# A change to a kernel

A Trainium2 kernel in raw Bass. Each change is traced through the code before it is run; then its result is given, and at the end why.

## The inputs

From the reference program:

~~~python
kernel_name = 'mk_vit_tower_d2_tok_img256_r4_578780'
~~~

The reference program's inputs, by name, type and shape:

~~~text
x: float32 [4, 1, 1024, 64]
L0_tok_d_gamma_batched: float32 [1024, 1024]
L0_tok_Wq: float32 [64, 64]
L0_tok_bq: float32 [64]
L0_tok_Wk: float32 [64, 64]
L0_tok_bk: float32 [64]
L0_tok_Wv: float32 [64, 64]
L0_tok_bv: float32 [64]
L0_tok_Wo: float32 [64, 64]
L0_tok_bo: float32 [64]
L0_tok_prelu_a: float32 []
L0_attn_ln_gamma: float32 [64]
L0_attn_ln_beta: float32 [64]
L0_attn_Wq: float32 [64, 64]
L0_attn_bq: float32 [64]
L0_attn_Wk: float32 [64, 64]
L0_attn_bk: float32 [64]
L0_attn_Wv: float32 [64, 64]
L0_attn_bv: float32 [64]
L0_attn_Wpos: float32 [64, 64]
L0_attn_u_bias: float32 [4, 16]
L0_attn_v_bias: float32 [4, 16]
L0_attn_Wout: float32 [64, 64]
L0_attn_bout: float32 [64]
L0_ffn_ln1_w: float32 [64]
L0_ffn_ln2_w: float32 [64]
L0_ffn_wq: float32 [64, 64]
L0_ffn_wk: float32 [32, 64]
L0_ffn_wv: float32 [32, 64]
L0_ffn_wo: float32 [64, 64]
L0_ffn_router_w: float32 [8, 64]
L0_ffn_w1: float32 [8, 170, 64]
L0_ffn_w2: float32 [8, 64, 170]
L0_ffn_w3: float32 [8, 170, 64]
L1_attn_W: float32 [64, 64]
L1_attn_b: float32 [64]
L1_ffn_Wg: float32 [64, 8]
L1_ffn_bg: float32 [8]
L1_ffn_W1: float32 [8, 64, 256]
L1_ffn_b1: float32 [8, 256]
L1_ffn_W2: float32 [8, 256, 64]
L1_ffn_b2: float32 [8, 64]
~~~

## The kernel

This version passes the check below. Parts that the changes do not touch are left out, as marked.

~~~python
from contextlib import ExitStack
import numpy as np
import concourse.bass as bass
from concourse import mybir
from concourse.alu_op_type import AluOpType as ALU
F32 = mybir.dt.float32
F32R = mybir.dt.float32r
BF16 = mybir.dt.bfloat16
F16 = mybir.dt.float16
I32 = mybir.dt.int32
U32 = mybir.dt.uint32
ACT = mybir.ActivationFunctionType
X = mybir.AxisListType.X
P = 128
B, T, D = 4, 1024, 64
NC = T // P
HALF = 512
H, DH = 4, 16
E = 8
# ... lines 20 to 22 left out
GH = 256
NG = E * GH // P
TOPK = 64
DUP = D // DH
PREP = 3
# ... lines 28 to 36 left out
EXPONENTS = [-0.5, -0.5, 0.5]
POWERS = [(1, 0), (2, 0), (1, 0), (2, 1), (1, 2), (1, 0)]
# ... lines 39 to 47 stand in the diff
        views[name] = tensor[:, at:at + width]
        at += width
# ... lines 50 to 71 left out
def build(nc, t, out):
    with ExitStack() as ctx:
        def sb(name, shape, dt=F32):
            return ctx.enter_context(nc.sbuf_tensor(name, shape, dt))
        sems = {}
        def sem(name):
            if name not in sems:
                sems[name] = ctx.enter_context(nc.semaphore(name))
            return sems[name]
# ... lines 81 to 83 left out
        ident, parts, prelu, b1e = (view[n] for n in ("identity", "parts", "prelu", "b1"))
# ... lines 85 to 88 left out
        projections = sb("projections_sb", [D + 1, sum(w for _, w in PROJECTIONS)])
        view = parts_of(projections, PROJECTIONS)
# ... lines 91 to 99 stand in the diff
        m_lo = region[0:D, LO].rearrange("p (w q n) -> p w q n", w=2, q=NQ)
        m_hi = region[:, HI][:, 0:2 * NQ * P].rearrange("p (w q n) -> p w q n", w=2, q=NQ)
        m_down = region[:, HI][:, 2 * NQ * P:3 * NQ * P].rearrange("p (q n) -> p q n", q=NQ)
        e_lo = region[0:D, 0:NG * P].rearrange("p (q n) -> p q n", q=NG)
# ... lines 104 to 106 left out
        kept = {n: nc.dram_tensor(f"kept_{n}", shape, F32, kind="Internal").ap() for n, shape in
                (("m_lo", (D, 2 * NQ * P)), ("m_hi", (P, 3 * NQ * P)), ("e_lo", (D, NG * P)), ("e_hi", (P, 2 * NG * P)))}
        exponents = sb("exponents", [P, len(EXPONENTS), NC])
# ... lines 110 to 117 stand in the diff
        area = sb("area", [P, 6 * T + 8])
        assert nc.sbuf_base == base + 4 * (6 * T + 8)
        def at(name, offset, shape, dt=F32R):
            return nc.alloc_sbuf_tensor_at(name, shape, dt, offset=base + 4 * offset)
        q1 = at("q1", 0, [P, 2, T + 1])
        q2 = at("q2", 2 * T + 8, [P, 2, T])
        q2_late = at("q2_late", 4 * T + 8, [P, 2, T])
# ... lines 125 to 128 left out
        assert nc.sbuf_base == rounded_at + 8 * HALF
        probs = sb("probs", [P, 2, 4, T])
        probsT_at = -(-nc.sbuf_base // 32) * 32
        probsT = sb("probsT", [P, 2, SPLIT, HALF], F32R)
# ... lines 133 to 147 stand in the diff
        cosb = sb("cosb", [P, 2, T])
        work = sb("work", [P, T])
# ... lines 150 to 168 left out
        S = [ctx.enter_context(nc.psum_tensor(f"scores{i}", [P, T], F32)) for i in range(2)]
        R = [ctx.enter_context(nc.psum_tensor(f"ring{i}", [P, HALF], F32)) for i in range(2)]
        C = [ctx.enter_context(nc.psum_tensor(f"context{i}", [P, HALF], F32)) for i in range(2)]
        def f(ap):
            return ap.bitcast(F32)
# ... lines 174 to 176 left out
        def load_gate(load):
            by_tile = t["gateT"].rearrange("(c p) t -> p c t", p=P)
            load(gate_a[:], by_tile[:, 0:6, :])
            load(cosb[:], by_tile[:, 6:8, :])
        a_q_hi, a_q_lo, a_keys = (stack_a[:, k * T:(k + 1) * T] for k in range(3))
        rounded_wide = rounded[:].rearrange("p a t -> p (a t)")
# ... lines 183 to 189 stand in the diff
        raw_down = raw[:, 2 * NQ * P:2 * NQ * P + NQ * D]
        raw_e = raw[:, 2 * NQ * P + NQ * D:2 * NQ * P + NQ * D + NG * P]
        raw_e_down = work[:]
        e_hi_made = big[:, 6 * T:6 * T + NG * P].bitcast(F32R)
# ... lines 194 to 199 left out
        below = [work[:], nc.alloc_sbuf_tensor_at("below", [P, T], F32, offset=rounded_at)[:]]
# ... lines 201 to 206 left out
        def half(j):
            return slice(j * HALF, (j + 1) * HALF)
# ... lines 209 to 212 left out
        def over_features(ap):
            return ap.rearrange("p (c o) -> p c o", o=1).to_broadcast([P, NC, D])
# ... lines 215 to 221 stand in the diff
            def _(pool):
                for n, (where, value) in enumerate(fills):
                    if n:
                        pool.wait_ge(zeroed, n)
                    nc.gpsimd.memset(where, value).then_inc(zeroed, 1)
# ... lines 227 to 232 left out
            def loader(engine, signal, count):
                def load(dst, src):
                    count[0] += 1
                    engine.dma_start(dst, src).then_inc(signal, 16)
                return load
            @block.sync
            def _(sp):
                load = loader(sp, sem("weights_loaded"), n_weights)
                load(raw[:, 0:2 * NQ * P + NQ * D + NG * P], t["experts_up"])
                load(raw_e_down, t["experts_down"])
                load = loader(sp, loaded, n_loads)
# ... lines 244 to 257 left out
                sp.dma_start(cosb[:], by_tile[:, 6:8, :]).then_inc(sem("first_gate"), 16)
                sp.wait_ge(sem("first_gate"), 32)
# ... lines 260 to 267 stand in the diff
                for dst, src, _ in up_parts:
                    nc.scalar.activation(dst, src, ACT.Copy).then_inc(sem("weights_hi"), 1)
# ... lines 270 to 275 left out
            def _(dve):
                for i, (hi, src, lo) in enumerate(up_parts):
                    dve.wait_ge(sem("weights_hi"), i + 1)
                    nc.vector.tensor_tensor(lo, src[0:D, :], f(hi[0:D, :]), ALU.subtract).then_inc(sem("weights_lo"), 1)
                for i, (dst, src) in enumerate(down_parts):
                    hi, lo = both_halves(dst)
# ... lines 282 to 285 left out
                n = [0]
                def step(ins):
# ... lines 288 to 304 stand in the diff
                    if k < 2:
                        src = wqk_raw[:, 0:D].rearrange("m (g t d) -> m t g d", g=2, t=2)[:, k]
                    else:
                        src = wqk_raw[:, D:D + 2 * DH].rearrange("m (g d) -> m g d", g=2)
                    src = src.rearrange("m g (o d) -> m g o d", o=1)
                    out_ = qk_c[:, k].rearrange("m x (g k d) -> m x g k d", g=2, k=DUP)
                    for x, d0, s0, w in ((0, 0, 0, DH), (1, 0, DH // 2, DH // 2), (1, DH // 2, 0, DH // 2)):
                        step(nc.vector.tensor_copy(out_[:, x, :, :, d0:d0 + w],
# ... lines 313 to 319 stand in the diff
                    step(nc.vector.tensor_copy(hi[:], pe_raw[:, i, :]))
                    for b in range(2):
# ... lines 322 to 335 stand in the diff
                self.name, self.groups, self.causal = name, groups, causal
# ... lines 337 to 349 left out
            def wait_slot(self, eng, k):
# ... lines 351 to 353 left out
                if kind == "T":
                    eng.wait_ge(self.s("lo"), self.t_at[(x, j)] + 1)
# ... lines 356 to 364 left out
            def bank(self, *step):
# ... lines 366 to 368 left out
            def tensor(self, pe, scores, values, fix=None, prepare=None, make_values=None, after_scores=None):
                for kind, x, j in self.steps:
                    if after_scores and (kind, x, j) == ("T", 0, 0):
                        after_scores()
                    if kind == "P":
                        self.wait_wide(pe, self.turn[(kind, x, j)])
                        prepare(x, j, self.bank(kind, x, j)).then_inc(self.s("prep"), 1)
                    elif kind == "S":
                        self.wait_wide(pe, self.turn[(kind, x, j)])
                        ins = scores(x)
                        if fix is None:
                            ins.then_inc(self.s("scores"), 1)
# ... lines 381 to 385 left out
                    elif kind == "T":
# ... lines 387 to 390 left out
                        for a in range(w // P, 4):
                            ins = nc.tensor.transpose(R[k % 2][:, chunk(a)], probs[:, x % 2, a, chunk(j)], ident[:])
# ... lines 393 to 420 left out
        AB = Attend("B", 2 * H, prep=True)
        AC = Attend("C", 2 * H, causal=True)
        AD = Attend("D", 2)
        lasting = set(sems) | {"stored"}
        with nc.Fori(0, B) as seq:
            with nc.Block() as block:
                @block.sync
                def _(sp):
# ... lines 429 to 432 left out
                    for hh in range(H):
                        b = hh % 2
                        copy = lambda dst, src: sp.dma_start(f(dst), f(src)).then_inc(sem("B_copied"), 16)
# ... lines 436 to 463 left out
                def _(pool):
                    def hidden_lo(name, rounds):
                        for n in range(rounds):
# ... lines 467 to 471 left out
                            nc.gpsimd.tensor_tensor(probsT[:, 1, n % SPLIT, :], hidden[:, n % 3, :],
                                                    f(probsT[:, 0, n % SPLIT, :]), ALU.subtract)\
                                .then_inc(sem(f"{name}_lo"), 1)
                    for n, (k, p) in enumerate(POWERS):
                        pool.wait_ge(sem("power_base"), n + 1)
                        nc.gpsimd.tensor_tensor(roots[:, 0:k], bases[:, 0:k], exponents[:, p:p + k], ALU.pow)\
                            .then_inc(sem("powered"), 1)
                        if n == 0:
                            for i, pad in enumerate((f(q1[:, :, T:T + 1]), f(q2_late[0:D, :, T - 1:T]))):
                                if i:
                                    pool.wait_ge(sem("padded"), i)
                                nc.gpsimd.memset(pad, 0.0).then_inc(sem("padded"), 1)
                        if n == 0:
                            turned = sem("B_prep_pool")
                            for hh in range(H):
                                pool.wait_ge(sem("B_prep_dve"), 4 * hh + 2)
# ... lines 488 to 490 left out
                                nc.gpsimd.tensor_tensor(work[:], cosb[:, 0, :], cosb[:, 1, :], ALU.add).then_inc(turned, 1)
                                pool.wait_ge(turned, 2 * hh + 1)
                                pool.wait_ge(sem("B_prep_act"), 3 * hh + 2)
                                nc.gpsimd.tensor_tensor(q1[D:P, hh % 2, 0:T], work[D:P, :], f(rounded_wide[D:P, :]), ALU.subtract)\
                                    .then_inc(turned, 1)
                        if n == SEARCH_POWER:
                            for m in range(BY_VECTOR, NC):
                                pool.wait_ge(sem("D_signs"), (NC - BY_VECTOR) * (COUNTS - 1) + m - BY_VECTOR + 1)
                                if m > BY_VECTOR:
# ... lines 500 to 502 left out
                        for name, power, rounds in (("M", SWIGLU_POWER, 2 * NQ), ("E", len(POWERS) - 1, 2 * NG)):
                            if n == power:
                                if name == "E":
                                    pool.wait_ge(sem("D_products"), AD.n_products())
                                pool.wait_ge(sem("powered"), n + 1)
# ... lines 508 to 511 left out
                def _(pe):
                    mm = nc.tensor.matmul
                    def project(dst, w, src, k, done):
                        for j in range(2):
                            ins = mm(dst(j), w, src[0:k, half(j)], start=True, stop=True)
                        ins.then_inc(done, 1)
                    def by_token(dst, src, w, k, n, done):
                        for c in range(NC):
                            ins = mm(dst[:, c * n:(c + 1) * n], src[0:k, chunk(c)], w, start=True, stop=True)
                        ins.then_inc(done, 1)
                    def up(bank, lo, hi, j):
                        mm(bank, hi, x_stack[:, half(j)], start=True, stop=False)
                        return mm(bank, lo, x_stack[0:D, half(j)], start=False, stop=True)
                    def turn(src, done):
                        for c in range(NC):
                            ins = nc.tensor.transpose(S[0][0:D, chunk(c)], src[:, c, :], ident[:])
                        ins.then_inc(done, 1)
                    def normalise(x):
                        pe.wait_ge(sem(f"{x}_recip"), 1)
                        for i in range(NC):
                            ins = nc.tensor.transpose(S[0][0:D, chunk(i)], work[:, i * D:(i + 1) * D], ident[:])
                        ins.then_inc(sem(f"{x}_spread"), 1)
                    project(lambda j: S[0][:, half(j)], tok_w["q"][:], fm, D + 1, sem("A_q"))
                    project(lambda j: S[1][:, half(j)], tok_w["k"][:], fm, D + 1, sem("A_k"))
                    by_token(R[0], fm, tok_w["v"][:], D + 1, D, sem("A_v"))
                    pe.wait_ge(sem("A_q_hi"), 1)
                    pe.wait_ge(sem("A_split"), 2)
                    for s in range(NC + 1):
                        if s < NC:
                            if s >= 2:
                                pe.wait_ge(sem("A_gated"), s - 1)
                            for j in range(2):
                                mm(S[s % 2][:, half(j)], a_keys[:, chunk(s)], a_q_hi[:, half(j)],
                                   start=True, stop=False)
                                ins = mm(S[s % 2][:, half(j)], a_keys[:, chunk(s)], a_q_lo[:, half(j)],
                                         start=False, stop=True)
                            ins.then_inc(sem("A_scores"), 1)
                        if s >= 1:
# ... lines 550 to 552 left out
                            for j in range(2):
                                ins = mm(C[j][0:D, :], v_tok[:, s - 1, :], probs[:, 0, (s - 1) % 2, half(j)],
                                         start=(s == 1), stop=(s == NC))
                            ins.then_inc(sem("A_products"), 1)
                    pe.wait_ge(sem("A_mix_copied"), 2)
# ... lines 558 to 568 stand in the diff
                           skip_group_check=True)
                        return mm(dst, q2_late[:, b, chunk(i)], k2_late[:, b, j0:j1], start=False, stop=True,
                                  skip_group_check=True)
                    def scores_b(n):
                        hh, i = n // NC, n % NC
                        b, bank = hh % 2, AB.bank("S", n, 0)
                        if i == 0:
                            pe.wait_ge(sem("B_prep_dve"), 4 * (hh + 1))
                            pe.wait_ge(sem("B_prep_act"), 3 * (hh + 1))
                            pe.wait_ge(sem("B_prep_pool"), 2 * (hh + 1))
                            pe.wait_ge(sem("B_copied"), 64 * (hh + 1))
                        if n == 0:
                            pe.wait_ge(sem("padded"), 2)
                        edge = (i + 1) * P
                        for j0, j1 in ((0, min(edge, HALF)), (HALF, edge)):
                            if j1 > j0:
                                mm(bank[:, j0:j1], q1[:, b, chunk(i)], k1[:, j0:j1], start=True, stop=False,
                                   skip_group_check=True)
                                mm(bank[:, j0:j1], q2[:, b, chunk(i)], k2[:, b, j0:j1], start=False, stop=True,
# ... lines 588 to 591 left out
                    def fix_b(n, bank):
# ... lines 593 to 595 left out
                        return mm(bank[:, 256:256 + j1 - i * P], q2[D:P, b, chunk(i)], k2[D:P, b, i * P:j1],
                                  start=True, stop=True, skip_group_check=True)
                    AB.tensor(pe, scores_b, lambda x, j: v_pad[:, j, x // 2, :], fix_b, prepare_b,
                              lambda: by_token(C[0], fm, wv_b[:], D + 1, D, sem("B_v")))
                    normalise("B")
                    pe.wait_ge(sem("B_context"), 2)
                    by_token(R[0], fm2, wout_b[:], D + 1, D, sem("B_out"))
                    pe.wait_ge(sem("normalised"), 2)
# ... lines 604 to 615 stand in the diff
                    by_token(C[0], fm, wv_c[:], D, 2 * DH, sem("C_v"))
                    for x in range(2):
# ... lines 618 to 632 left out
                    by_token(R[0], fm2, wo_c[:], D, D, sem("C_out"))
# ... lines 634 to 636 left out
                    by_token(R[0], fm, router[:], D, E, sem("M_logits"))
                    def spread_gates(name):
                        pe.wait_ge(sem(f"{name}_gates"), 1)
                        for c in range(NC):
                            ins = nc.tensor.transpose(C[c // 4][0:E, chunk(c % 4)], gates[:, c, :], ident[:])
                        ins.then_inc(sem(f"{name}_gates_turned"), 1)
# ... lines 643 to 654 left out
                    def sum_by_token(name):
                        for j in range(2):
                            pe.wait_ge(sem(f"{name}_summed"), j + 1)
                            for c in range(4 * j, 4 * j + 4):
                                ins = nc.tensor.transpose(S[0][:, c * D:(c + 1) * D], context_sum[:, chunk(c)], ident[0:D, 0:D])
                        ins.then_inc(sem(f"{name}_by_token"), 1)
# ... lines 661 to 688 left out
                    for c in range(NC):
                        ins = nc.tensor.transpose(S[0][:, chunk(c)], work[:, chunk(c)], ident[:])
# ... lines 691 to 697 left out
                    def scores_d(n):
                        for j in range(2):
                            mm(S[n % 2][:, half(j)], d_stack[:, chunk(n)], d_hi[:, half(j)], start=True, stop=False)
                            ins = mm(S[n % 2][:, half(j)], d_stack[:, chunk(n)], d_lo[:, half(j)],
# ... lines 702 to 705 left out
                    for c in range(NC):
                        ins = nc.tensor.transpose(S[0][:, c * D:(c + 1) * D], context_sum[:, chunk(c)], ident[0:D, 0:D])
# ... lines 708 to 735 left out
                def _(act):
                    fn = nc.scalar.activation
                    def copy(dst, src):
                        return fn(dst, src, ACT.Copy)
                    def softmax_of(att, width):
                        scored = []
                        def exponential():
                            if scored:
                                x = scored.pop()
                                g, a = x // 4, x % 4
                                act.wait_ge(att.s("max"), x + 1)
                                if g >= 2:
                                    act.wait_ge(att.s("turned"), att.t_until(g - 2))
                                w = width(x)
                                fn(probs[:, g % 2, a, 0:w], att.bank("S", x, 0)[:, 0:w], ACT.Exp, bias=nmax[:, x:x + 1],
                                   accum_out=rsum[:, x:x + 1])\
                                    .then_inc(att.s("probs"), 1)
# ... lines 753 to 769 left out
                    copy(a_q_hi, S[0][:]).then_inc(sem("A_q_hi"), 1)
                    act.wait_ge(sem("A_k"), 1)
                    copy(a_k_hi, S[1][:]).then_inc(sem("A_k_hi"), 1)
                    act.wait_ge(sem("A_v"), 1)
                    copy(toks(v_tok[:]), R[0][:]).then_inc(sem("A_v_copied"), 1)
                    act.wait_ge(sem("A_products"), NC)
                    for j in range(2):
                        copy(fm2[0:D, half(j)], C[j][0:D, :]).then_inc(sem("A_mix_copied"), 1)
# ... lines 778 to 783 stand in the diff
                            g = group(hh)
                            copy(v_pad[:, :, hh, hh * DH:(hh + 1) * DH], src[:, :, g * DH:(g + 1) * DH])\
                                .then_inc(sem(f"{x}_v_hi"), 1)
                    turned_due = []
                    def round_turned():
                        if turned_due:
                            hh = turned_due.pop()
                            act.wait_ge(sem("B_prep_pool"), 2 * hh + 1)
                            copy(q1[0:D, hh % 2, 0:T], work[0:D, :]).then_inc(sem("B_prep_act"), 1)
                            if hh:
                                act.wait_ge(sem("B_prep_dve"), 4 * hh)
                            copy(rounded_wide[D:P, :], work[D:P, :]).then_inc(sem("B_prep_act"), 1)
                    def prepare_b(hh, k):
# ... lines 797 to 800 left out
                        elif k == 2:
                            act.wait_ge(sem("B_prep"), PREP * hh + k + 1)
                            act.wait_ge(sem("B_prep_pool"), 2 * hh + 2)
                            copy(rounded_wide, AB.bank("P", hh, k)[:]).then_inc(sem("B_prep_act"), 1)
                    softmax_of(AB, lambda n: T)
                    def context(x):
                        act.wait_ge(sem(f"{x}_products"), {"B": AB, "C": AC, "D": AD}[x].n_products())
                        for j in range(2):
                            copy(context_sum[:, half(j)], C[j][D:P, :]).then_inc(sem(f"{x}_ctx_copied"), 1)
                    context("B")
# ... lines 811 to 816 stand in the diff
                        act.wait_ge(sem("C_rope"), (6, 10, 14)[n])
                        copy(stack_a[:, k * T:(k + 1) * T], work[:]).then_inc(sem("C_rounded"), 1)
# ... lines 819 to 824 left out
                    fn(fm[0:D, :], S[0][0:D, :], ACT.Identity, scale=affine[:, 3:4]).then_inc(sem("M_fm"), 1)
                    fn(x_stack[0:D, :], S[0][0:D, :], ACT.Identity, scale=affine[:, 3:4]).then_inc(sem("M_fm"), 1)
                    act.wait_ge(sem("M_shifted"), 1)
                    fn(gl[:, 1], gl[:, 1], ACT.Exp).then_inc(sem("M_exp"), 1)
                    def gates_hi(name):
                        act.wait_ge(sem(f"{name}_gates_turned"), 1)
                        act.wait_ge(sem(f"{name}_cleared"), 1)
                        for j in range(2):
                            copy(gate_stack[0:E, half(j)], C[j][0:E, :]).then_inc(sem(f"{name}_gates_hi"), 1)
                    def hidden_hi(name, n):
# ... lines 835 to 837 left out
                        copy(probsT[:, 0, n % SPLIT, :], hidden[:, n % 3, :]).then_inc(sem(f"{name}_hi"), 1)
                    def experts_sum(name, per_half):
                        for j in range(2):
                            act.wait_ge(sem(f"{name}_down"), per_half * (j + 1))
                            copy(context_sum[:, half(j)], C[j][D:P, :]).then_inc(sem(f"{name}_sum_copied"), 1)
                    for n in range(2 * NQ + 1):
                        if n < 2 * NQ:
# ... lines 845 to 847 left out
                            fn(activated[:, n % 3, :], S[n % 2][:, half(0)], ACT.Silu).then_inc(sem("M_silu"), 1)
# ... lines 849 to 854 left out
                    copy(fm[0:D, :], S[0][0:D, :]).then_inc(sem("D_fm"), 1)
                    act.wait_ge(sem("D_v"), 1)
                    copy(v_d[:, :, 0:D], R[0][:].rearrange("p (c d) -> p c d", d=D)).then_inc(sem("D_v_hi"), 1)
                    act.wait_ge(sem("D_turned_unit"), 1)
                    copy(d_hi, S[0][:]).then_inc(sem("D_unit_hi"), 1)
# ... lines 860 to 867 left out
                    for k in range(COUNTS):
                        act.wait_ge(sem("D_threshold"), k + 1)
                        for x in range(BY_VECTOR, NC):
                            if k == 0 and x == BY_VECTOR:
                                act.wait_ge(sem("D_halved"), NC - BY_VECTOR)
                            fn(unread[:, 3 + x - BY_VECTOR, :], halved[x], ACT.Sign, bias=threshold[k % 2][:, x:x + 1],
                               scale=-1.0, accum_out=count[:, x:x + 1]).then_inc(sem("D_signs"), 1)
# ... lines 875 to 907 left out
                def _(dve):
                    v = nc.vector
                    own, n_own = sem("dve_own"), [0]
                    def step(ins):
                        ins.then_inc(own, 1)
                        n_own[0] += 1
                        dve.wait_ge(own, n_own[0])
# ... lines 915 to 921 left out
                        dve.wait_ge(sem("powered"), n_powers[0])
# ... lines 923 to 935 left out
                        v.tensor_reduce(nmax[:, n:n + 1], att.bank("S", n, 0)[:, 0:width], X, ALU.max, negate=True)\
                            .then_inc(att.s("max"), 1)
                    def normalise(x):
                        att = {"B": AB, "C": AC, "D": AD}[x]
# ... lines 940 to 985 left out
                    def gates_lo(name):
                        for j in range(2):
                            dve.wait_ge(sem(f"{name}_gates_hi"), j + 1)
                            v.tensor_tensor(gate_stack[D // 2:D // 2 + E, half(j)], C[j][0:E, :],
                                            f(gate_stack[0:E, half(j)]), ALU.subtract).then_inc(sem(f"{name}_gates_lo"), 1)
# ... lines 991 to 1001 left out
                    v.tensor_tensor(a_q_lo, S[0][:], f(a_q_hi), ALU.subtract).then_inc(sem("A_split"), 1)
# ... lines 1003 to 1013 left out
                    step(v.tensor_scalar(toks(sq[:]), y, 0.0, prelu[:, 0:1], ALU.min, ALU.mult))
                    dve.wait_ge(sem("stored"), 16 * seq + 16)
                    step(v.scalar_tensor_tensor(toks(h[:]), y, 0.0, toks(sq[:]), ALU.max, ALU.add))
# ... lines 1017 to 1022 stand in the diff
                        if k < 2:
# ... lines 1024 to 1027 left out
                            v.tensor_tensor(cosb[:, k, :], bank[:], (turn_cos, turn_sin)[k][:], ALU.mult).then_inc(done, 1)
                        else:
                            dve.wait_ge(sem("B_prep_act"), 3 * hh + 3)
                            v.scalar_tensor_tensor(q2[D:P, b, :], f(rounded_wide[0:D, :]), parts[0:D, 1:2], bank[0:D, :],
                                                   ALU.mult, ALU.add).then_inc(done, 1)
                            v.scalar_tensor_tensor(k2[D:P, b, :], f(rounded_wide[D:P, :]), parts[D:P, 2:3], bank[D:P, :],
                                                   ALU.mult, ALU.add).then_inc(done, 1)
                    content_due = []
                    for kind, x, j in AB.steps:
# ... lines 1037 to 1043 left out
                        elif kind == "F":
                            i, k, bank = x % NC, AB.slot[("F", x, 0)], AB.bank("S", x, 0)
# ... lines 1046 to 1050 left out
                            v.copy_predicated(bank[:, i * P:i * P + w], next_mask[:, 0:w],
                                              R[k % 2][:, 256:256 + w]).then_inc(AB.s("fixed"), 1)
# ... lines 1053 to 1071 left out
                    dve.wait_ge(sem("C_fm"), 1)
# ... lines 1073 to 1148 left out
                    twice = work[:].rearrange("p (c r d) -> p c r d", c=NC, r=2)
# ... lines 1150 to 1283 left out
                    v.tensor_tensor(gl[:, 1], gl[:, 0], e_bcast(gs[:, 0]), ALU.subtract).then_inc(sem("E_shifted"), 1)
# ... lines 1285 to 1309 left out
def tables():
    div = np.exp(np.arange(0, D, 2, dtype=np.float32) * np.float32(-np.log(10000.0) / D)).astype(np.float64)
    pos = np.arange(T, dtype=np.float64)
# ... lines 1313 to 1321 left out
    i, j = np.arange(P)[:, None], np.arange(P + 1)
    bf16 = mybir.dt.np(BF16)
    rows, of = np.arange(D)[:, None, None], np.arange(NQ)[None, :, None]
# ... lines 1325 to 1331 stand in the diff
            "masks": np.concatenate([j >= i + 2, j == i + 1], 1).astype(np.int32),
            "future": np.where(j[:P] > i, -1e30, 0.0).astype(bf16), "parts": f32(parts), "gate_rows": f32(gate_rows)}
def laid_out(inp):
# ... lines 1335 to 1337 left out
    att = {n: a["L0_attn_" + n] for n in ("ln_gamma", "ln_beta", "Wq", "bq", "Wk", "bk", "Wv", "bv", "Wpos", "u_bias",
                                          "v_bias", "Wout", "bout")}
    ffn = {n: a["L0_ffn_" + n] for n in ("ln1_w", "ln2_w", "wq", "wk", "wv", "wo", "router_w", "w1", "w2", "w3")}
    gelu = {n: a["L1_ffn_" + n] for n in ("Wg", "bg", "W1", "b1", "W2", "b2")}
    none = lambda *shape: np.zeros(shape, np.float32)
    def below(w, b=None):
        return np.concatenate([w, none(1, w.shape[1]) if b is None else b.reshape(1, -1)])
    x = a["x"].reshape(B, T, D).transpose(0, 2, 1)
    r = {"xT": np.concatenate([x, x[-1:]]), "gateT": a["L0_tok_d_gamma_batched"].T, "b2": gelu["b2"]}
    packed = {"tok_q": np.tile(below(tok["Wq"], tok["bq"]), (1, 2)), "tok_k": np.tile(below(tok["Wk"], tok["bk"]), (1, 2)),
# ... lines 1348 to 1350 left out
              "causal_o": below(ffn["wo"].T), "causal_v": below(ffn["wv"].T), "router": below(ffn["router_w"].T),
              "affine": below(np.stack([att["ln_gamma"], att["ln_beta"], ffn["ln1_w"], ffn["ln2_w"]], 1))}
    r["projections"] = np.concatenate([packed[n] for n, _ in PROJECTIONS], 1)
# ... lines 1354 to 1365 stand in the diff
        w = ffn[n].transpose(2, 0, 1)
        rests = none(D, E // 2, 2, D)
        rests[:, :, :, 0:REST] = w[:, :, P:HID].reshape(D, E // 2, 2, REST)
# ... lines 1369 to 1378 left out
def kernel(**inputs):
    from concourse import bacc, bass_utils
    nc = bacc.Bacc("TRN2", target_bir_lowering=False, num_devices=1)
    arrays, aps = {}, {}
    for name, a in laid_out(inputs).items():
        arrays[f"in_{name}"] = a
        aps[name] = nc.dram_tensor(f"in_{name}", a.shape, mybir.dt.from_np(a.dtype), kind="ExternalInput").ap()
# ... lines 1386 to 1389 left out
~~~

## The check

Each version is built for the chip and then run in the instruction-level simulator with its race detector on. The run must end, and the outputs must be finite and agree with the reference within bounds. A version can fail by a data race, a semaphore race, a deadlock, NaN or inf, wrong values, a read of memory that it has not written, or a refusal by the build. The simulator fills memory that was never written with NaN and refuses most reads of bytes that still belong to an earlier tile.

## Change 1, to the kernel above

~~~diff
--- before.py
+++ after.py
@@ -39,9 +39,10 @@
 SWIGLU_POWER, SEARCH_POWER = 2, 4
 INPUTS = ["xT", "gateT", "projections", "columns", "attention_64", "attention_16", "positions", "experts_up",
           "experts_down", "b2", "rot_cos", "rot_sin", "rope_cos", "rope_sin", "masks", "future", "gate_rows"]
+POSW = 5 * D // 2
 PROJECTIONS = [("tok_q", 2 * D), ("tok_k", 2 * D), ("tok_v", D), ("tok_o", D), ("v", D), ("out", D), ("cosine_v", D),
                ("gelu_gate", E), ("causal_o", D), ("causal_v", 2 * DH), ("router", E), ("affine", 4)]
-COLUMNS = [("identity", P), ("parts", 3), ("prelu", 1), ("b1", NG)]
+COLUMNS = [("identity", P), ("parts", 4), ("prelu", 1), ("b1", NG)]
 def parts_of(tensor, packing):
     at, views = 0, {}
     for name, width in packing:
@@ -91,9 +92,9 @@
         tok_w = {n: view["tok_" + n] for n in "qkvo"}
         wv_b, wout_b, w_d, wg_e = (view[n] for n in ("v", "out", "cosine_v", "gelu_gate"))
         wo_c, wv_c, router, affine = (view[n][0:D] for n in ("causal_o", "causal_v", "router", "affine"))
-        posw = sb("posw", [D + 1, H, 4 * D])
-        qkw = sb("qkw", [D + 1, H, 2, D])
-        qk_hi, qk_lo = sb("qk_hi", [P, 3, 2, P], F32R), sb("qk_lo", [D, 3, 2, P], F32R)
+        posw_hi, posw_lo = sb("posw_hi", [P, H, POSW], F32R), sb("posw_lo", [D + 2, H, POSW], F32R)
+        qkw_hi, qkw_lo = sb("qkw_hi", [P, H, 2 * D], F32R), sb("qkw_lo", [D + 2, H, 2 * D], F32R)
+        qk_hi = sb("qk_hi", [P, 3, 2, P], F32R)
         b2e = sb("b2e", [E, D])
         region = sb("region", [P, 2 * NQ * P + 3 * NQ * P], F32R)
         LO, HI = slice(0, 2 * NQ * P), slice(2 * NQ * P, 5 * NQ * P)
@@ -110,8 +111,13 @@
         lowest = sb("lowest", [P, NC, E])
         first_key = sb("first_key", [P, E])
         fm = sb("fm", [D + 1, T])
-        fm2 = sb("fm2", [D + 1, T])
-        context_sum = sb("context_sum", [D, T])
+        fm2_at = -(-nc.sbuf_base // 32) * 32
+        fm2 = sb("fm2", [D + 2, T])
+        ones_stack = nc.alloc_sbuf_tensor_at("ones_stack", [D + 2, T], F32R, offset=fm2_at)
+        halves_at = -(-nc.sbuf_base // 32) * 32
+        halves = sb("halves", [P, T])
+        context_sum = halves[0:D, :]
+        qk_lo = nc.alloc_sbuf_tensor_at("qk_lo", [P, 3, 2, P], F32R, offset=halves_at)[D:P]
         v_d = sb("v_d", [P, NC, P], F32R)
         v_pad = sb("v_pad", [P, NC, H, P], F32R)
         base = -(-nc.sbuf_base // 32) * 32
@@ -133,15 +139,17 @@
         assert nc.sbuf_base == probsT_at + 8 * SPLIT * HALF
         stack_a = probsT[:].rearrange("p a b t -> p (a b t)")
         big = probs[:].rearrange("p a b t -> p (a b t)")
-        at16 = H * (D + 1)
+        at16 = H * (D + 2)
         wqT_b = big[0:DH, 0:at16].rearrange("d (h m) -> d h m", h=H)
         vb16 = big[0:DH, at16:at16 + H]
-        wpos = big[0:DH, at16 + H:at16 + H + H * 4 * D].rearrange("d (h m) -> d h m", h=H)
+        wpos = big[0:DH, at16 + H:at16 + H + H * POSW].rearrange("d (h m) -> d h m", h=H)
         pe_raw = big[:, 3072:3072 + 2 * T].rearrange("p (a t) -> p a t", a=2)
         at64 = 3072 + 2 * T
-        u_row = big[0:D + 1, at64:at64 + D]
-        qk_raw = big[0:D + 1, at64 + D:at64 + 3 * D].rearrange("m (a n) -> m a n", a=2)
+        u_row = big[0:D + 2, at64:at64 + D]
+        qk_raw = big[0:D + 2, at64 + D:at64 + 3 * D].rearrange("m (a n) -> m a n", a=2)
         wqk_raw = big[0:D, at64 + 3 * D:at64 + 4 * D + 2 * DH]
+        at_copies = at64 + 4 * D + 2 * DH
+        qk_copies = big[0:D + 2, at_copies:at_copies + 2 * H * D].rearrange("m (h a n) -> m h a n", h=H, a=2)
         qk_c = context_sum[:, 0:6 * P].rearrange("m (k x n) -> m k x n", k=3, x=2)
         activated, gated, hidden = (big[:, 3 * i * HALF:3 * (i + 1) * HALF].rearrange("p (b t) -> p b t", b=3)
                                     for i in range(3))
@@ -183,7 +191,9 @@
         a_k_hi = rounded_wide
         c_stack = q2[:, 0, :], q2[:, 1, :], q2_late[:, 0, :]
         d_hi, d_lo, d_stack = q1[:, 0, 0:T], q1[:, 1, 0:T], q2_late[:, 1, :]
+        x_hi_below = v_d[D:P].rearrange("p c d -> p (c d)")
         x_stack = rounded[:].rearrange("p a t -> p (a t)")
+        b_stack = v_d[:].rearrange("p c d -> p (c d)")
         gate_stack = v_d[D:P].rearrange("p c d -> p (c d)")
         raw = gate_raw[:]
         raw_up = raw[:, 0:2 * NQ * P]
@@ -215,7 +225,7 @@
         with nc.Block() as block:
             zeroed, loaded, made = sem("zeroed"), sem("loaded"), sem("made")
             fills = [(f(v_pad[:]), 0.0)]
-            fills += [(fm[D:D + 1, :], 1.0), (fm2[D:D + 1, :], 1.0)]
+            fills += [(fm[D:D + 1, :], 1.0), (fm2[D:D + 2, :], 1.0)]
             fills += [(exponents[:, i], value) for i, value in enumerate(EXPONENTS)] + [(lowest[:], -3.0e38)]
             fills += [(first_key[:, e:e + 1], float(E - e)) for e in range(E)]
             @block.gpsimd
@@ -260,8 +270,8 @@
             @block.scalar
             def _(act):
                 load = loader(act, loaded, n_loads)
-                load(big[0:DH, 0:at16 + H + H * 4 * D], t["attention_16"])
-                load(big[0:D + 1, at64:at64 + 4 * D + 2 * DH], t["attention_64"])
+                load(big[0:DH, 0:at16 + H + H * POSW], t["attention_16"])
+                load(big[0:D + 2, at64:at_copies], t["attention_64"])
                 load(projections[:], t["projections"])
                 load(columns[:], t["columns"])
                 act.wait_ge(sem("weights_loaded"), 16 * n_weights[0])
@@ -288,17 +298,24 @@
                     ins.then_inc(made, 1)
                     n[0] += 1
                     dve.wait_ge(made, n[0])
-                bqv = wqT_b[:, :, D:D + 1].rearrange("d h o -> d (h o)")
-                step(nc.vector.tensor_tensor(bqv, bqv, vb16, ALU.add))
+                def in_parts(hi, lo, src):
+                    step(nc.vector.tensor_copy(hi[0:D + 2], src))
+                    step(nc.vector.scalar_tensor_tensor(lo, f(hi[0:D + 2]), parts[0:D + 2, 3:4], src, ALU.mult, ALU.add))
+                    step(nc.vector.tensor_copy(hi[D:P], src[0:D]))
+                for i in range(2):
+                    bqv = wqT_b[:, :, D + i:D + i + 1].rearrange("d h o -> d (h o)")
+                    step(nc.vector.tensor_tensor(bqv, bqv, vb16, ALU.add))
                 step(nc.vector.tensor_scalar(wqT_b[:], wqT_b[:], 0.125, None, ALU.mult))
-                step(nc.vector.tensor_tensor(qk_raw[D:D + 1, 0, :], qk_raw[D:D + 1, 0, :], u_row[D:D + 1, :], ALU.add))
+                step(nc.vector.tensor_tensor(qk_raw[D:D + 2, 0, :], qk_raw[D:D + 2, 0, :], u_row[D:D + 2, :], ALU.add))
                 step(nc.vector.tensor_scalar(qk_raw[:, 0, :], qk_raw[:, 0, :], 0.125, None, ALU.mult))
                 for i in range(2):
                     nc.vector.tensor_copy(
-                        qkw[:, :, i, :].rearrange("m h (k d) -> m h k d", k=DUP),
-                        qk_raw[:, i, :].rearrange("m (h o d) -> m h o d", h=H, o=1).to_broadcast([D + 1, H, DUP, DH]))\
+                        qk_copies[:, :, i, :].rearrange("m h (k d) -> m h k d", k=DUP),
+                        qk_raw[:, i, :].rearrange("m (h o d) -> m h o d", h=H, o=1).to_broadcast([D + 2, H, DUP, DH]))\
                         .then_inc(made, 1)
                     n[0] += 1
+                dve.wait_ge(made, n[0])
+                in_parts(qkw_hi[:], qkw_lo[:], qk_copies.rearrange("m h a n -> m h (a n)"))
                 dve.wait_ge(made, n[0])
                 step(nc.vector.tensor_scalar(wqk_raw[:, 0:D], wqk_raw[:, 0:D], 0.25, None, ALU.mult))
                 for k in range(3):
@@ -313,7 +330,7 @@
                                                    src[:, :, :, s0:s0 + w].to_broadcast([D, 2, DUP, w])))
                 step(nc.vector.tensor_copy(qk_hi[0:D], qk_c))
                 step(nc.vector.tensor_copy(qk_hi[D:P], f(qk_hi[0:D])))
-                step(nc.vector.tensor_tensor(qk_lo[:], qk_c, f(qk_hi[0:D]), ALU.subtract))
+                step(nc.vector.tensor_tensor(qk_lo, qk_c, f(qk_hi[0:D]), ALU.subtract))
                 step(nc.vector.tensor_copy(ident_bf[:], ident[:]))
                 step(nc.vector.tensor_copy(region[D:P, 0:NQ * P], big[D:P, 0:NQ * P]))
                 for i, (hi, low) in enumerate(((k1, k2), (k1_late, k2_late))):
@@ -322,14 +339,15 @@
                         step(nc.vector.tensor_tensor(low[0:D, b, :], pe_raw[0:D, i, :], f(hi[0:D, :]), ALU.subtract))
                 for hh in range(H):
                     dve.wait_ge(sem("posw_ready"), hh + 1)
-                    nc.vector.tensor_copy(posw[:, hh, :], R[hh % 2][0:D + 1, 0:4 * D]).then_inc(sem("posw_copied"), 1)
+                    in_parts(posw_hi[:, hh, :], posw_lo[:, hh, :], R[hh % 2][0:D + 2, 0:POSW])
+                    nc.vector.drain().then_inc(sem("posw_copied"), 1)
             @block.tensor
             def _(pe):
-                pe.wait_ge(made, 2)
+                pe.wait_ge(made, 3)
                 for hh in range(H):
                     if hh >= 2:
                         pe.wait_ge(sem("posw_copied"), hh - 1)
-                    nc.tensor.matmul(R[hh % 2][0:D + 1, 0:4 * D], wqT_b[:, hh, :], wpos[:, hh, :],
+                    nc.tensor.matmul(R[hh % 2][0:D + 2, 0:POSW], wqT_b[:, hh, :], wpos[:, hh, :],
                                      start=True, stop=True).then_inc(sem("posw_ready"), 1)
         class Attend:
             def __init__(self, name, groups, causal=False, prep=False):
@@ -558,11 +576,13 @@
                     by_token(R[1], fm2, tok_w["o"][:], D + 1, D, sem("A_out"))
                     pe.wait_ge(sem("normalised"), 1)
                     turn(xn, sem("x_turned"))
-                    pe.wait_ge(sem("B_fm"), 1)
+                    pe.wait_ge(sem("B_fm"), 4)
                     def prepare_b(hh, k, bank):
-                        w = posw[:, hh, k * P:(k + 1) * P] if k < 2 else qkw[:, hh].rearrange("m a n -> m (a n)")
+                        hi, lo = (qkw_hi, qkw_lo) if k == 2 else (posw_hi, posw_lo)
+                        w = slice(0, P) if k == 2 else slice(k * D // 2, k * D // 2 + P)
                         for j in range(2):
-                            ins = mm(bank[:, half(j)], w, fm[:, half(j)], start=True, stop=True)
+                            mm(bank[:, half(j)], lo[:, hh, w], ones_stack[:, half(j)], start=True, stop=False)
+                            ins = mm(bank[:, half(j)], hi[:, hh, w], b_stack[:, half(j)], start=False, stop=True)
                         return ins
                     def late_scores(dst, b, i, j0, j1):
                         mm(dst, q1[:, b, i * P + 1:(i + 1) * P + 1], k1_late[:, j0:j1], start=True, stop=False,
@@ -604,12 +624,14 @@
                     turn(xn, sem("x_turned"))
                     def project_c(k, x, banks):
                         for j in range(2):
-                            ins = up(banks[j], qk_lo[:, k, x, :], qk_hi[:, k, x, :], j)
+                            mm(banks[j], qk_lo[:, k, x, :], x_hi_below[:, half(j)], start=True, stop=False)
+                            ins = mm(banks[j], qk_hi[:, k, x, :], x_stack[:, half(j)], start=False, stop=True)
                         ins.then_inc(sem("C_proj"), 1)
+                    pe.wait_ge(sem("C_fm"), 2)
                     pe.wait_ge(sem("C_rope"), 1)
                     project_c(1, 0, [R[j][:] for j in range(2)])
                     project_c(1, 1, [C[j][:] for j in range(2)])
-                    pe.wait_ge(sem("C_fm"), 2)
+                    pe.wait_ge(sem("C_fm"), 3)
                     project_c(0, 0, [S[0][:, half(j)] for j in range(2)])
                     project_c(0, 1, [S[1][:, half(j)] for j in range(2)])
                     pe.wait_ge(sem("C_rope"), 5)
@@ -778,6 +800,8 @@
                     act.wait_ge(sem("x_turned"), 1)
                     fn(fm[0:D, :], S[0][0:D, :], ACT.Identity, bias=affine[:, 1:2], scale=affine[:, 0:1])\
                         .then_inc(sem("B_fm"), 1)
+                    fn(ones_stack[0:D, :], S[0][0:D, :], ACT.Identity, bias=affine[:, 1:2], scale=affine[:, 0:1])\
+                        .then_inc(sem("B_fm"), 1)
                     def values_hi(x, width, group):
                         for hh in range(H):
                             src = C[0][:, 0:NC * width].rearrange("p (c d) -> p c d", d=width)
@@ -811,6 +835,8 @@
                     act.wait_ge(sem("x_turned"), 2)
                     for dst in (x_stack, fm):
                         if dst is fm:
+                            act.wait_ge(sem("C_fm"), 1)
+                            copy(x_hi_below, f(x_stack[0:D, :])).then_inc(sem("C_fm"), 1)
                             act.wait_ge(sem("C_rope"), 1)
                         fn(dst[0:D, :], S[0][0:D, :], ACT.Identity, scale=affine[:, 2:3]).then_inc(sem("C_fm"), 1)
                     for n, k in enumerate((1, 0, 2)):
@@ -1017,6 +1043,12 @@
                     center(h[:])
                     power(root_base(0, 1e-5 * 1e-5, 1.0 + 1e-5))
                     scaled(xn[:], xc[:], roots[:, 0]).then_inc(sem("normalised"), 1)
+                    dve.wait_ge(sem("B_fm"), 1)
+                    x_hi = v.tensor_copy(b_stack[0:D, :], fm[0:D, :])
+                    x_hi.then_inc(sem("B_fm"), 1)
+                    dve.wait_ge(sem("B_fm"), 3)
+                    v.tensor_tensor(b_stack[D:P, :], fm[0:D, :], f(b_stack[0:D, :]), ALU.subtract)\
+                        .then_inc(sem("B_fm"), 1)
                     def prepare_b(hh, k):
                         b, bank, done = hh % 2, AB.bank("P", hh, k), sem("B_prep_dve")
                         dve.wait_ge(sem("B_prep"), PREP * hh + k + 1)
@@ -1325,7 +1357,7 @@
     expert = np.where(of < E, of, 2 * (of - E) + np.arange(P)[None, None, :] // D)
     gate_rows = (rows % (D // 2) == expert).reshape(D, NQ * P)
     copy = np.arange(P) % D // DH
-    parts = -np.stack([np.arange(P) >= D, copy % 2 == 1, copy >= 2], axis=1).astype(np.float32)
+    parts = -np.stack([np.arange(P) >= D, copy % 2 == 1, copy >= 2, np.arange(P) != D], axis=1).astype(np.float32)
     f32 = lambda a: np.ascontiguousarray(a, dtype=np.float32)
     return {"positions": f32(np.tile(np.concatenate([pe_early, pe_late], 1), (2, 1))),
             "rot_cos": f32(rot_cos), "rot_sin": f32(rot_sin), "rope_cos": f32(rope_cos), "rope_sin": f32(rope_sin),
@@ -1354,12 +1386,15 @@
     packed = {"identity": np.eye(P, dtype=np.float32), "parts": tab.pop("parts"),
               "prelu": np.tile(a["L0_tok_prelu_a"].reshape(1, 1), (P, 1)), "b1": gelu["b1"].reshape(NG, P).T}
     r["columns"] = np.concatenate([packed[n] for n, _ in COLUMNS], 1)
-    r["attention_64"] = np.concatenate([below(none(D, D), att["u_bias"]), below(att["Wq"], att["bq"]),
-                                        below(att["Wk"], att["bk"]), below(ffn["wq"].T), below(ffn["wk"].T)], 1)
+    def twice(arrays, axis):
+        whole = np.concatenate(arrays, axis)
+        return np.concatenate([whole, whole[D:D + 1]])
+    r["attention_64"] = twice([below(none(D, D), att["u_bias"]), below(att["Wq"], att["bq"]),
+                       below(att["Wk"], att["bk"]), below(ffn["wq"].T), below(ffn["wk"].T)], 1)
     heads = att["Wq"].T.reshape(H, DH, D)
-    with_bias = np.concatenate([heads, att["bq"].reshape(H, DH, 1)], 2).transpose(1, 0, 2).reshape(DH, -1)
+    with_bias = np.concatenate([heads] + 2 * [att["bq"].reshape(H, DH, 1)], 2).transpose(1, 0, 2).reshape(DH, -1)
     sine, cosine = (att["Wpos"][k::2].T.reshape(H, DH, D // 2) for k in range(2))
-    pos = np.concatenate([sine, cosine] * 2 + [cosine, sine] * 2, 2).transpose(1, 0, 2).reshape(DH, -1)
+    pos = np.concatenate([sine, cosine] * 2 + [sine], 2).transpose(1, 0, 2).reshape(DH, -1)
     r["attention_16"] = np.concatenate([with_bias, att["v_bias"].T, pos], 1)
     ups = []
     for n in ("w1", "w3"):
~~~

### Trace

1. Hunks in order.
- H1: `POSW` = 160; `parts` widens to 4 columns.
- H2: `posw`, `qkw` become F32R pairs, hi `[128, 4, w]`, lo `[66, 4, w]`; `qk_lo` leaves this place.
- H3: `fm2` gets 66 rows; `ones_stack` is an F32R alias at `fm2_at`; `halves` `[128, T]` holds `context_sum` in rows 0:64 and `qk_lo` in rows 64:128.
- H4: `at16` = 264; `u_row`, `qk_raw` get 66 rows; new `qk_copies` in `big`.
- H5: `x_hi_below` = `v_d[64:128]`, `b_stack` = `v_d`, both flattened.
- H6: fill of `fm2[64:66]` with 1.0.
- H7: two loads resized.
- H8: `in_parts`; two bias adds; `made` counts shift.
- H9: `qk_lo` subtract writes partitions 64:128.
- H10: `posw` split from `R[hh % 2]`; `drain` increments `posw_copied`; PE waits `made >= 3`.
- H11: PE `B_fm` wait 1→4; `prepare_b` makes two matmuls per half.
- H12: `project_c` reordered, reads `x_hi_below`; `C_fm` waits 2 and 3.
- H13: ACT writes `ones_stack[0:64]`, increments `B_fm`.
- H14: ACT copies `x_stack[0:64]` to `x_hi_below`, increments `C_fm`.
- H15: DVE writes `b_stack`, two `B_fm` increments, waits 1 and 3.
- H16, H17: host tables.

2. Layout in `big` (8192 columns). `attention_16`: 264 + 4 + 4·160 = 908 columns, host side 4·66 + 4 + 4·160 = 908, below `pe_raw` at 3072. `at64` = 5120, `at_copies` = 5120 + 256 + 32 = 5408, equal to the old end of the load. `qk_copies` spans 5408:5920, in bounds; `e_hi_made` starts at 6144. `twice` yields 66 rows. The ranges are disjoint.

3. SBUF growth per partition. Old `posw` 4096 B + `qkw` 2048 B + `qk_lo` 3072 B = 9216 B. New 2·2560 + 2·2048 = 9216 B; `fm2` and `halves` stay at 4096 B each. The total is unchanged.

4. Positional columns. Old head layout in 32-column blocks: k=0 is [s,c,s,c], k=1 is [c,s,c,s]. New layout [s,c,s,c,s]; k=0 takes 0:128, k=1 takes 32:160 = [c,s,c,s]. The same columns result.

5. Arithmetic of the split. `parts[:, 3]` is −1 except 0 at row 64. So `lo` rows 0:64 = src − hi, row 64 = the bias rounded on write, row 65 = bias − bias_hi. `hi` rows 64:128 are then overwritten with src[0:64]. First matmul: W_lo·x_hi + b_hi + b_lo against the two ones rows. Second: W_hi·x_hi + W_hi·x_lo from `b_stack`. Contractions are 66 and 128 on both operands. Only lo·lo is dropped; the values hold.

6. Setup ordering. Steps on `made`: two bias adds (1, 2), scale of `wqT_b` (3); `pe.wait_ge(made, 3)` follows the last write of `wqT_b`. `dve.wait_ge(made, n[0])` precedes `in_parts` on `qk_copies`. Each `in_parts` instruction is a `step`, so the overwrite of `hi[64:128]` comes after the read of `hi[0:66]`. For hh=2, PE waits `posw_copied >= 1` before rewriting `R[0]`; for hh=3, `>= 2` before `R[1]`. The Trainium skill, "PSUM — Partial Sum Buffer", accepts a drain as carrier of a standalone completion increment. Each instruction has at most one PSUM input. The `qk_lo` subtract reads `qk_c` and `qk_hi[0:64]`, both from partition 0, and writes other partitions than `qk_c`. Closed by the `step` waits.

7. `project_c` operands. `qk_lo` and `x_hi_below` both start at partition 64 with 64 rows; all are F32R. Printed writers of `context_sum` touch rows 0:64 only, so `qk_lo` survives the loop.

8. `B_fm` increments per trip. ACT: a1 = write of `fm[0:64]`, a2 = write of `ones_stack[0:64]`, both after `act.wait_ge(sem("x_turned"), 1)`, with no wait between them. DVE: d1 = `x_hi`, after `dve.wait_ge(sem("B_fm"), 1)`; d2 = subtract, after `dve.wait_ge(sem("B_fm"), 3)`. Total 4, matching `pe.wait_ge(sem("B_fm"), 4)`.

9. Can each wait be met by different increments? Value 1: d1 and d2 lie behind the wait itself, so only ACT can supply it; the candidates are a1 and a2, on one strict FIFO queue with a1 first, and these two increments from one engine on one semaphore count as that engine's sequence. Value 2 is either a2 or d1, since nothing orders them, but no printed line waits for 2. Value 3: the arrival orders are a1, a2, d1 or a1, d1, a2; d2 is behind the wait. Either way the set is {a1, a2, d1}. Value 4 needs all four. The crossing increment at 3 differs by schedule, while the set does not. The wait at 3 therefore always covers d1, whose output d2 reads.

10. Hazards on the new B writes. a2 writes `fm2` bytes last read by PE in `by_token(R[1], fm2, tok_w["o"]...)`, which increments `A_out`. The `turn` behind `x_turned` waits `normalised >= 1`, which DVE raises after `center(h)`; `h` is built from `y`, and the lines that wait on `A_out` are left out. On the printed lines that matmul precedes the transposes, and matmuls complete in program order by the Trainium skill, "TensorE: Matmul & The Clock Gate". `x_turned` closes it. a1 and a2 both read `S[0]` on one engine; PE rewrites banks only after `B_fm >= 4`, which now covers both reads. d1 and d2 read SBUF only.

11. Name question. `ones_stack` rows 64:66 are written under the name `fm2` by the GpSimd fill, and read by PE under `ones_stack`. These are raw Bass tensors at fixed offsets, not pool tiles; the bytes are written and hold 1.0, exact in any rounding. After a2 writes rows 0:64 as `ones_stack`, the next use as `fm2` is the `B_context` write, then `by_token(R[0], fm2, ...)`. Whether the builder objects to an fp32 fill read as F32R is not shown; the Trainium skill does not say. This stays the open risk.

12. Lifetime of `b_stack` and `ones_stack` in B. PE reads them up to the last `prepare_b` (hh=3). `fm2` is rewritten after `B_products` and `normalise("B")`, later in PE order. `v_d` is otherwise written at M and E gates and `D_v`, later still. Across trips, the E-phase reads of `gate_stack` end with the block. `v_tok`'s allocation is left out.

13. `C_fm`. ACT increments: `x_stack[0:64]` (1), `x_hi_below` (2, after `act.wait_ge(sem("C_fm"), 1)`), `fm` (3). DVE's `dve.wait_ge(sem("C_fm"), 1)` still means `x_stack`. PE waits 2 before reading `x_hi_below`, and 3 before overwriting `S[0]`, which replaces the old 2 for the `fm` read of `S[0]`. `C_rope >= 1` is kept before the first `project_c`. The copy overwrites `b_stack[64:128]` after `x_turned >= 2`, later than every PE read in B. No cycle: increment 2 precedes ACT's `C_rope` wait. All printed increments come from ACT alone.

14. M gates. `gate_stack` shares `x_hi_below`; `gates_hi` waits on `M_cleared` and `M_gates_turned`. The clearing lines are left out; in program flow they follow phase C's projections.

15. Weighing. No fault is certain. Possible ones, in order met: a refusal over the F32R alias of `fm2`, then a semaphore complaint on the two-engine `B_fm`, where step 9 found fixed sets at 1, 3 and 4. The riskiest new access is the DVE subtract reading `b_stack[0:64]`, closed by `dve.wait_ge(sem("B_fm"), 3)`. The forecast is a pass.

Verdict before the run: it passes the check (chance of passing: 62 in 100).

### Result

The version read memory that it had not written, or went out of bounds.

~~~text
RuntimeError: Attempt to read data for sbuf tensor ones_stack_49 (id: 25) accessed memory that's potentially conflicting with
  - fm2 (line 76, 
~~~

## Trying a fix

The message, cut after "line 76,", refuses a read of `ones_stack` over bytes that still belong to `fm2`. ACT writes only `ones_stack[0:D, :]`. Rows 64:66 were filled as `fm2[D:D + 2, :]`, while `prepare_b` multiplies all 66 rows of `ones_stack[:, half(j)]`. Step 11 saw the two names but wrongly took the written bytes as enough. The new alias with that partial write set the fault off. This repair is to give rows 64:66 to `ones_stack` before the first `prepare_b`, and give them back to `fm2` before `by_token(R[0], fm2, wout_b[:], D + 1, ...)` and the next trip's `A_out` read. In-place ACT copies do both without storage; a separate tensor would take 4096 bytes per partition. `qk_lo` shares only rows that `context_sum` does not write.

~~~diff
--- before.py
+++ after.py
@@ -578,4 +578,5 @@
                     turn(xn, sem("x_turned"))
                     pe.wait_ge(sem("B_fm"), 4)
+                    pe.wait_ge(sem("B_ones"), 1)
                     def prepare_b(hh, k, bank):
                         hi, lo = (qkw_hi, qkw_lo) if k == 2 else (posw_hi, posw_lo)
@@ -620,4 +621,5 @@
                     normalise("B")
                     pe.wait_ge(sem("B_context"), 2)
+                    pe.wait_ge(sem("B_ones"), 2)
                     by_token(R[0], fm2, wout_b[:], D + 1, D, sem("B_out"))
                     pe.wait_ge(sem("normalised"), 2)
@@ -801,4 +803,5 @@
                     fn(fm[0:D, :], S[0][0:D, :], ACT.Identity, bias=affine[:, 1:2], scale=affine[:, 0:1])\
                         .then_inc(sem("B_fm"), 1)
+                    copy(ones_stack[D:D + 2, :], fm2[D:D + 2, :]).then_inc(sem("B_ones"), 1)
                     fn(ones_stack[0:D, :], S[0][0:D, :], ACT.Identity, bias=affine[:, 1:2], scale=affine[:, 0:1])\
                         .then_inc(sem("B_fm"), 1)
@@ -833,4 +836,5 @@
                             copy(context_sum[:, half(j)], C[j][D:P, :]).then_inc(sem(f"{x}_ctx_copied"), 1)
                     context("B")
+                    copy(fm2[D:D + 2, :], f(ones_stack[D:D + 2, :])).then_inc(sem("B_ones"), 1)
                     act.wait_ge(sem("x_turned"), 2)
                     for dst in (x_stack, fm):
~~~

Rows 64:66 now carry the name that each reader uses, and 1.0 survives both copies. PE waits for each handover; the copy back follows `B_products`, hence every `prepare_b` read, and only PE's second wait needs it. The new risks are one more semaphore and an in-place copy across an alias. The tracking of `qk_lo` beside `context_sum` remains untested, so a second fault is possible, but a pass is likelier. Chance of passing: 70 in 100.

The patched version passed the check.

The run confirms that the ownership complaint is gone with the change kept; the patched version was not run on a chip. Both copies store 1.0 over 1.0, so the patch only quiets the check. No run tested either copy or wait alone. The try's "only PE's second wait needs it" was too narrow: the next trip's `by_token(R[1], fm2, tok_w["o"][:], ...)` reads row 64 as `fm2`, and its first ACT copy reads rows 64 and 65. Row 65 is handed back only as that copy's source. The lines that rewrite `fm2[0:D, :]` before `B_context` are left out, so for those rows the handover rests on the run that passed.

## Why change 1 failed

The deciding rule comes from the check's description: most reads are refused while their bytes still belong to another tensor placed there. Before the change the bytes of `fm2` had no second printed name, and TensorE read its constant row as `fm2`, the name of the setup fill. No printed line overwrites the constant rows with another value, so by the code only the checker objects (not run on a chip).

The trace in hindsight. Step 11 reached the place and dismissed it: "These are raw Bass tensors at fixed offsets, not pool tiles". It assumed that the ownership check covers pool tiles only, and turned the matter into a question about the builder and F32R. Step 15 therefore ranked it as "a refusal over the F32R alias", the wrong class, and forecast a pass. What was missing was a comparison of rows per name, which the printed code allowed.

The numbers in steps 2 and 3 recount correctly (908, 5408, 5920, 9216 B), but step 3's "The total is unchanged" leaves out the fourth `parts` column, 4 B more per partition in `columns` before any alignment; this has no part in the fault. Step 12 says that `v_d` is otherwise written at M and E gates and `D_v`; that leaves out the phase C copy into `x_hi_below`, which step 13 then treats, and this too has no part in the fault. The two-engine `B_fm`, the second fault that step 15 named, stays in the patched version and passed the check; that settles nothing about the chip.

To carry over. When a change overlays a new tensor on an existing one with `alloc_sbuf_tensor_at`, compare the rows read under each name with the rows last written under that same name, constant rows filled at setup included. A row that both names read is to be rewritten at each handover, in both directions, since the simulator refuses most reads of bytes that still belong to the other name.
